# A change to a kernel

A Trainium2 kernel in Tile. Each change is traced through the code before it is run; then its result is given, and at the end why.

## The inputs

From the reference program:

~~~python
kernel_name = 'mk_decoder_postln_d2_seqx_r8_086ed8'
~~~

The reference program's inputs, by name, type and shape:

~~~text
x: float32 [32, 56, 128]
ctx_1024: float32 [32, 1500, 128]
L0_attn_wq: float32 [128, 128]
L0_attn_bq: float32 [128]
L0_attn_wk: float32 [128, 128]
L0_attn_bk: float32 [128]
L0_attn_wv: float32 [128, 128]
L0_attn_bv: float32 [128]
L0_attn_wo: float32 [128, 128]
L0_attn_bo: float32 [128]
L0_xattn_Wk: float32 [128, 128]
L0_xattn_Wv: float32 [128, 128]
L0_xattn_bv: float32 [128]
L0_xattn_Wq: float32 [128, 128]
L0_xattn_bq: float32 [128]
L0_xattn_Wo: float32 [128, 128]
L0_xattn_bo: float32 [128]
L0_ffn_w_up: float32 [8, 512, 128]
L0_ffn_w_down: float32 [8, 128, 512]
L0_ffn_b_up: float32 [8, 512]
L0_ffn_b_down: float32 [8, 128]
L0_ffn_w_router: float32 [8, 128]
L1_attn_ln_g: float32 [128]
L1_attn_ln_b: float32 [128]
L1_attn_mix_w: float32 [128, 1, 3]
L1_attn_mix_b: float32 [128]
L1_attn_Wi: float32 [128, 128]
L1_attn_bi: float32 [128]
L1_attn_Wsin: float32 [128, 32]
L1_attn_bsin: float32 [32]
L1_attn_Wd: float32 [128, 32]
L1_attn_bd: float32 [32]
L1_attn_Wsel: float32 [128, 32]
L1_attn_bsel: float32 [32]
L1_attn_Wso: float32 [32, 128]
L1_attn_bso: float32 [128]
L1_attn_Wg: float32 [128, 128]
L1_attn_bg: float32 [128]
L1_attn_Wout: float32 [128, 128]
L1_attn_bout: float32 [128]
L1_xattn_ln_gamma: float32 [128]
L1_xattn_ln_beta: float32 [128]
L1_xattn_w_q: float32 [128, 1024]
L1_xattn_w_kv: float32 [128, 2048]
L1_xattn_w_out: float32 [1024, 128]
L1_xattn_b_out: float32 [128]
L1_xattn_gate: float32 [1]
L1_ffn_shared_gate: float32 [256, 128]
L1_ffn_shared_up: float32 [256, 128]
L1_ffn_shared_down: float32 [128, 256]
L1_ffn_gate_w: float32 [8, 128, 256]
L1_ffn_up_w: float32 [8, 128, 256]
L1_ffn_down_w: float32 [8, 256, 128]
L1_ffn_router_w: float32 [8, 128]
L1_ffn_routing_bias: float32 [8]
~~~

## The kernel

This version passes the check below. Parts that the changes do not touch are left out, as marked.

~~~python
import math
from contextlib import ExitStack
import concourse.bass as bass
import concourse.tile as tile
from concourse import mybir
from concourse.masks import make_identity
from concourse._compat import with_exitstack
F32 = mybir.dt.float32
AF = mybir.ActivationFunctionType
ALU = mybir.AluOpType
AX = mybir.AxisListType
B, S, D, SK = 32, 56, 128, 1500
TP = 2 * S
NPAIR = B // 2
NJ = 2
G = 2 * NJ
T = NJ * TP
GROUPS = [[0], [1]] + [[p, p + 1] for p in range(2, NPAIR, 2)]
NG = len(GROUPS)
H0, DH0, WIN = 16, 8, 32
H1, DH1 = 16, 64
E = 8
U0, U1 = 512, 256
SD = 32
PK, CK = 125, 12
PSPLIT = 112
NS, CS = 3, 4
EPS = 1e-5
NEG = -1.0e30
SQ = [
    "wq0", "wk0", "wv0", "wo0", "xq0", "xk0", "xv0", "xo0", "wi1", "wg1", "wout1",
]
C_SIN = len(SQ) * D
C_DEC = C_SIN + SD
C_SEL = C_DEC + SD
C_R0 = C_SEL + SD
C_R1 = C_R0 + E
N_SQ = C_R1 + E
VEC = [
    "bq0", "bk0", "bv0", "xbq0", "xbv0", "lng1", "lnb1", "mixb1", "mw0", "mw1", "mw2",
    "bi1", "bg1", "bso1", "xg1", "xb1",
]
C_BUP = len(VEC)
N_VEC = C_BUP + E * U0 // D
SVEC = ["bsin1", "bdec1", "bsel1"]
ROW = ["bo0", "xbo0", "bout1", "xbo1"]
C_RB = len(ROW) * D
C_GATE = C_RB + E
N_ROW = C_GATE + 1
CYCLE = 1 / 2400
MATMUL_MIN, TRANSPOSE = 0.23, 0.145
PRE_US, POST_US, PAIR_US = 74.0, 31.0, 80.5
PROJECT_US = 3.6
BLOCKS = ((0, 512), (512, 384))
# ... lines 55 to 74 left out
):
    nc = tc.nc
    PSUM = bass.MemoryType.PSUM
    P = 128
    NQ = H1 * S
    const = ctx.enter_context(tc.tile_pool(name="const", bufs=1))
    p_s = ctx.enter_context(tc.tile_pool(name="p_s", bufs=3, space=PSUM))
    p_v = ctx.enter_context(tc.tile_pool(name="p_v", bufs=2, space=PSUM))
    p_t = ctx.enter_context(tc.tile_pool(name="p_t", bufs=1, space=PSUM))
    p_f = ctx.enter_context(tc.tile_pool(name="p_f", bufs=2, space=PSUM))
    dram = ctx.enter_context(tc.tile_pool(name="dram", bufs=1, space=bass.MemoryType.DRAM))
    place = {"aside": None}
    def bank(pool, tag):
        if pool is p_f and place["aside"]:
            pool, tag = p_s, "s"
        return pool.tile([P, 512], F32, tag=tag, name=tag)
    class Aside:
        def __init__(self, parts, thread):
            self.parts, self.thread = [[t, 0] for t in parts], thread
            self.slots, self.turn = {}, {}
        def tile(self, shape, tag, bufs):
            n = math.prod(shape[1:])
            if tag not in self.slots:
                self.slots[tag], self.turn[tag] = [], 0
                for _ in range(bufs):
                    part = next(p for p in self.parts if p[1] + n <= p[0].shape[1])
                    assert part is not self.parts[-1] or self.thread.over
                    self.slots[tag].append(part[0][:, part[1] : part[1] + n])
                    part[1] += n
            t = self.slots[tag][self.turn[tag]]
            self.turn[tag] = (self.turn[tag] + 1) % len(self.slots[tag])
            t = t[: shape[0]]
            if len(shape) == 3:
                t = t.rearrange("p (a b) -> p a b", a=shape[1])
            return t
    class Shelf:
        def __init__(self, name, bufs):
            self.pool, self.bufs = ctx.enter_context(tc.tile_pool(name=name, bufs=bufs)), bufs
        def tile(self, shape, dtype, tag, name, bufs=None):
            if place["aside"]:
                return place["aside"].tile(shape, tag, bufs or self.bufs)
            return self.pool.tile(shape, dtype, tag=tag, name=name, bufs=bufs or self.bufs)
    clock = {"pe": 0.0}
    def mm(ps, lhsT, rhs, start=True, stop=True):
        nc.tensor.matmul(ps, lhsT=lhsT, rhs=rhs, start=start, stop=stop)
        n = math.prod(rhs.shape[1:])
        k, m = lhsT.shape[0], math.prod(lhsT.shape[1:])
        part = 0.5 if k <= 32 else 0.25 if m <= 32 else 0.5 if m <= 64 else 1.0
        clock["pe"] += part * max(4 * n * CYCLE + 0.016, MATMUL_MIN)
    def tr(ps, in_):
        k = in_.shape[0]
        nc.tensor.transpose(ps, in_, ident[:k, :k])
        clock["pe"] += TRANSPOSE
    ident = const.tile([P, P], F32, name="ident")
    make_identity(nc, ident)
    sq = const.tile([P, N_SQ], F32, name="sq")
    nc.sync.dma_start(sq[:, : 4 * D], sq_w[:, : 4 * D])
    vec = const.tile([P, N_VEC], F32, name="vec")
    nc.sync.dma_start(vec, vecs)
    row = const.tile([P, N_ROW], F32, name="row")
    nc.sync.dma_start(row, rows.to_broadcast([P, N_ROW]))
    svec = const.tile([SD, len(SVEC)], F32, name="svec")
    nc.sync.dma_start(svec, svecs)
    wso = const.tile([SD, D], F32, name="wso")
    nc.sync.dma_start(wso, wso1)
    bdn = const.tile([E, D], F32, name="bdn")
    nc.sync.dma_start(bdn, bdn0)
    w_sh = const.tile([P, 3 * U1], F32, name="w_sh")
    m1 = const.tile([P, H1, D], F32, name="m1")
    n1 = const.tile([P, H1, D], F32, name="n1")
    cxN = [const.tile([PK, CK, D + 1], F32, name=f"cxN{i}") for i in range(2)]
    amN = [const.tile([PK, CK, D + 1], F32, name=f"amN{i}") for i in range(2)]
    amT = const.tile([P, CK * PK], F32, name="amT")
    for t in (*cxN, *amN):
        nc.gpsimd.memset(t[:, :, D : D + 1], 1.0)
    memT = [dram.tile([P, CK * PK], F32, tag=f"memT{b}", name=f"memT{b}") for b in range(B)]
    qo = [const.tile([P, 2, NQ], F32, name=f"qo{i}") for i in range(3)]
    qpad0 = const.tile([P, G, 64], F32, name="qpad")
    nc.gpsimd.memset(qpad0, 0.0)
    hp0 = const.tile([P, G, S + 2], F32, name="hp")
    nc.gpsimd.memset(hp0, 0.0)
    def load_context(t, b):
        rows_of = mem[b].rearrange("(p c) d -> p c d", p=PK)
        for lo, hi in ((0, PSPLIT), (PSPLIT, PK)):
            nc.sync.dma_start(t[lo:hi, :, :D], rows_of[lo:hi])
    def sqw(name):
        i = SQ.index(name)
        return sq[:, i * D : (i + 1) * D]
    def vcol(name):
        i = VEC.index(name)
        return vec[:, i : i + 1]
    def rowb(name):
        i = ROW.index(name)
        return row[:TP, i * D : (i + 1) * D]
    hmask = const.tile([P, H0], F32, name="hmask")
    nc.gpsimd.memset(hmask, 1.0)
    nc.gpsimd.affine_select(
        out=hmask, in_=hmask, compare_op=ALU.is_ge, fill=0.0, base=0,
        pattern=[[-DH0, H0]], channel_multiplier=1,
    )
    nc.gpsimd.affine_select(
        out=hmask, in_=hmask, compare_op=ALU.is_ge, fill=0.0, base=DH0 - 1,
        pattern=[[DH0, H0]], channel_multiplier=-1,
    )
    hmask4 = const.tile([P, 4], F32, name="hmask4")
    nc.vector.tensor_reduce(hmask4, hmask.rearrange("p (g r) -> p r g", g=4), AX.X, ALU.max)
    vmask = const.tile([P, 4, 32], F32, name="vmask")
    nc.gpsimd.memset(vmask, 1.0)
    for base, sign, op in ((0, 1, ALU.is_ge), (DH0 - 1, -1, ALU.is_ge)):
        nc.gpsimd.affine_select(
            out=vmask, in_=vmask, compare_op=op, fill=0.0, base=base,
            pattern=[[-sign * DH0, 4], [sign, 32]], channel_multiplier=0,
        )
    wmask = const.tile([TP, TP], F32, name="wmask")
    nc.gpsimd.memset(wmask, 0.0)
    for base, step, mult in ((WIN, -1, 1), (WIN, 1, -1)):
        nc.gpsimd.affine_select(
            out=wmask, in_=wmask, compare_op=ALU.is_ge, fill=NEG, base=base,
            pattern=[[step, TP]], channel_multiplier=mult,
        )
    nc.gpsimd.affine_select(
        out=wmask[:, :S], in_=wmask[:, :S], compare_op=ALU.is_ge, fill=NEG,
        base=S - 1, pattern=[[0, S]], channel_multiplier=-1,
    )
    nc.gpsimd.affine_select(
        out=wmask[:, S:], in_=wmask[:, S:], compare_op=ALU.is_ge, fill=NEG,
        base=-S, pattern=[[0, S]], channel_multiplier=1,
    )
    eid = const.tile([TP, NJ, E], F32, name="eid")
    nc.gpsimd.iota(
        eid, pattern=[[0, NJ], [1, E]], base=0, channel_multiplier=0,
        allow_small_or_imprecise_dtypes=True,
    )
    eid_far = const.tile([TP, NJ, E], F32, name="eid_far")
    nc.gpsimd.tensor_scalar(eid_far, eid, float(E), None, ALU.add)
    mhalf = const.tile([P, 1], F32, name="mhalf")
    nc.gpsimd.memset(mhalf, -0.5)
    tgate = const.tile([P, 1], F32, name="tgate")
    nc.scalar.activation(tgate, row[:, C_GATE : C_GATE + 1], AF.Tanh)
    gbias = const.tile([TP, D], F32, name="gbias")
    nc.gpsimd.tensor_scalar(gbias, rowb("xbo1"), tgate[:TP], None, ALU.mult)
    hbg = const.tile([P, 1], F32, name="hbg")
    nc.gpsimd.tensor_scalar(hbg, vcol("bg1"), 0.5, None, ALU.mult)
    hsv = const.tile([SD, len(SVEC)], F32, name="hsv")
    nc.gpsimd.tensor_scalar(hsv, svec, 0.5, None, ALU.mult)
    hwso = const.tile([SD, D], F32, name="hwso")
    nc.gpsimd.tensor_scalar(hwso, wso, 0.5, None, ALU.mult)
    def fold_heads(hw):
        for dst, a, b, sc in ((m1, 0, 1, DH1**-0.5), (n1, 2, 3, 1.0)):
            for q in range(2):
                for par in range(2):
                    ps = bank(p_v, "v")
                    r0 = par * DH1
                    for i in range(4):
                        mm(
                            ps[:, i * D : (i + 1) * D],
                            hw[r0 : r0 + DH1, a, 4 * q + i, :],
                            hw[r0 : r0 + DH1, b, 4 * q + i, :],
# ... lines 233 to 238 left out
    sbig = ctx.enter_context(tc.tile_pool(name="sbig", bufs=1))
    mid = Shelf("mid", 1)
    work = Shelf("work", 2)
    tiny = Shelf("tiny", 4)
    wst = ctx.enter_context(tc.tile_pool(name="wst", bufs=2))
    def here(tile, tag):
        return place["aside"].tile(tile.shape, tag, 1) if place["aside"] else tile
    def contexts_0():
        return amN if place["aside"] else cxN
    def wide_tile(tag, n=T, bufs=1):
        return work.tile([P, T], F32, tag=tag, name=tag, bufs=bufs)[:, :n]
    def tok_tile(tag, bufs=2):
        return work.tile([TP, D], F32, tag=tag, name=tag, bufs=bufs)
    def big_tile(i):
        return mid.tile([P, H0 * TP], F32, tag=f"big{i}", name=f"big{i}")
    def hidden_tile():
        return mid.tile([P, U0 // D, T], F32, tag="hT", name="hT", bufs=2)
    def pair(t, j):
        return t[:, j * TP : (j + 1) * TP]
    def linear(lhsT, rhs, n, m=P):
        ps = bank(p_f, "f")
        mm(ps[:m, :n], lhsT, rhs)
        return ps[:m, :n]
    def affine(out, in_, bias, scale=1.0):
        nc.scalar.activation(out, in_, AF.Identity, bias=bias, scale=scale)
    def transposed(tiles):
        ps = bank(p_f, "f")
        for j, t in enumerate(tiles):
            tr(pair(ps, j), t)
        return ps[:, : len(tiles) * TP]
    def to_features(tiles, tag):
        t = wide_tile(tag)[:, : len(tiles) * TP]
        nc.vector.tensor_copy(t, transposed(tiles))
        return t
    def moments(r):
        st = tiny.tile([TP, 6], F32, tag="st", name="st")
        nc.vector.bn_stats(st, r)
        mv = tiny.tile([TP, 2], F32, tag="mv", name="mv")
        nc.vector.bn_aggr(mv, st)
        return mv
    def scaled(r, mv, mul, add, tag, bufs=2):
        rs = tiny.tile([TP, 1], F32, tag="rs", name="rs")
        nc.gpsimd.tensor_scalar(rs, mv[:, 1:2], mul, add, ALU.mult, ALU.add)
        nc.gpsimd.tensor_tensor(rs, rs, mhalf[:TP], ALU.pow)
        y = tok_tile(tag, bufs)
        nc.vector.tensor_scalar(y, r, mv[:, 0:1], rs, ALU.subtract, ALU.mult)
        return y
    def normalize(r, tag, bufs=2):
        return scaled(r, moments(r), 1.0, EPS, tag, bufs)
    def normalize_twice(r, tag, bufs=2):
        mv = moments(r)
        h = scaled(r, mv, 1.0 + EPS, EPS * EPS, "h")
        return scaled(r, mv, 1.0, EPS, tag, bufs), h
    def plus(a, b, tag="r"):
        r = tok_tile(tag)
        nc.vector.tensor_tensor(r, a, b, ALU.add)
        return r
    def ahead(a, b, tag="res", bufs=2):
        r = tok_tile(tag, bufs)
        nc.gpsimd.tensor_tensor(r, a, b, ALU.add)
        return r
    obias = const.tile([TP, D], F32, name="obias")
    nc.vector.tensor_tensor(
        obias, linear(vcol("bv0").to_broadcast([P, TP]), sqw("wo0"), D, TP), rowb("bo0"), ALU.add
    )
    HOP, NORM, LOAD = 2.5, 6.0, 14.0
    def self_attention(xs):
        nj, nt = len(xs), len(xs) * TP
        xT = to_features(xs, "xT")
        res = [ahead(t, obias) for t in xs]
        yield HOP
        qT, kT, oT = wide_tile("qT0", nt), wide_tile("kT0", nt), wide_tile("oT0", nt)
        affine(qT, linear(sqw("wq0"), xT, nt), vcol("bq0"))
        yield 0
        affine(kT, linear(sqw("wk0"), xT, nt), vcol("bk0"))
        yield 0
        vs, kbs = [], []
        for j in range(nj):
            v = hidden_tile().rearrange("p u t -> p (u t)")[:TP, : H0 * 32]
            v = v.rearrange("p (h f) -> p h f", h=H0)
            nc.vector.tensor_tensor(
                v.rearrange("p (i r) f -> p i r f", i=4),
                linear(pair(xT, j), sqw("wv0"), D, TP)
                .rearrange("p (i f) -> p i f", i=4).unsqueeze(2).to_broadcast([TP, 4, 4, 32]),
                vmask[:TP].unsqueeze(1).to_broadcast([TP, 4, 4, 32]),
                ALU.mult,
            )
            kb = mid.tile([P, 4, TP], F32, tag="kb", name="kb", bufs=2)
            nc.gpsimd.tensor_tensor(
                kb,
                pair(kT, j).unsqueeze(1).to_broadcast([P, 4, TP]),
                hmask4.unsqueeze(2).to_broadcast([P, 4, TP]),
                ALU.mult,
            )
            vs.append(v)
            kbs.append(kb)
            yield HOP
        w = 4 * TP
        for j in range(nj):
            s = big_tile(0)[:TP]
            s3 = s.rearrange("p (h k) -> p h k", h=H0)
            mx = tiny.tile([TP, H0], F32, tag="mx16", name="mx16")
            for i0 in (0, 2):
                pss = []
                for i in (i0, i0 + 1):
                    r = slice(32 * i, 32 * i + 32)
                    ps = bank(p_f, "f")
                    mm(ps[:TP, :w], pair(qT, j)[r], kbs[j][r].rearrange("p h k -> p (h k)"))
                    pss.append(ps)
                for i, ps in zip((i0, i0 + 1), pss):
                    c = slice(4 * i, 4 * i + 4)
                    nc.vector.scalar_tensor_tensor(
                        s3[:, c, :],
                        ps[:TP, :w].rearrange("p (h k) -> p h k", h=4),
                        DH0**-0.5,
                        wmask.unsqueeze(1).to_broadcast([TP, 4, TP]),
                        ALU.mult, ALU.add,
                    )
                    nc.vector.tensor_reduce(mx[:, c], s3[:, c, :], AX.X, ALU.max)
                    nc.vector.tensor_tensor(
                        s3[:, c, :], s3[:, c, :],
                        mx[:, c].unsqueeze(2).to_broadcast([TP, 4, TP]), ALU.subtract,
                    )
                    nc.scalar.activation(
                        s[:, i * w : (i + 1) * w], s[:, i * w : (i + 1) * w], AF.Exp
                    )
                yield 0
            yield 2.5
            st = big_tile(1)[:TP]
            st3 = st.rearrange("p (h q) -> p h q", h=H0)
            for i in range(4):
                ps = bank(p_f, "f")
                for h in range(4):
                    tr(ps[:TP, h * TP : (h + 1) * TP], s3[:, 4 * i + h, :])
                nc.scalar.copy(st[:, i * w : (i + 1) * w], ps[:TP, :w])
                yield 0
            yield HOP
            pz = bank(p_f, "f")
            for r in range(4):
                for i in range(4):
                    mm(
                        pz[32 * i : 32 * i + 32, :TP], vmask[:TP, r, :], st3[:, 4 * i + r, :],
                        start=(r == 0), stop=(r == 3),
                    )
            po = bank(p_f, "f")
            for r in range(4):
                for i in range(4):
                    mm(
                        po[32 * i : 32 * i + 32, :TP], vs[j][:, 4 * i + r, :],
                        st3[:, 4 * i + r, :], start=(r == 0), stop=(r == 3),
                    )
            rz = work.tile([P, TP], F32, tag="o0", name="o0", bufs=1)
            nc.vector.reciprocal(rz, pz[:, :TP])
            nc.vector.tensor_tensor(pair(oT, j), po[:, :TP], rz, ALU.mult)
            yield HOP
        ys = []
        for j in range(nj):
            ys.append(normalize(plus(linear(pair(oT, j), sqw("wo0"), D, TP), res[j]), "y"))
            yield 0
        yield NORM
        return ys
    def load_x0(pp):
        cxN = contexts_0()
        for i in range(2):
            b = 2 * pp + i
            load_context(cxN[i], b)
    def cross_attention_0(xs, g):
        nj, nt, nb = len(xs), len(xs) * TP, 2 * len(xs)
        cxN, qpad = contexts_0(), here(qpad0, "qpad")[:, :nb]
        xT = to_features(xs, "xT")
        res = [ahead(t, rowb("xbo0")) for t in xs]
        yield HOP
        qp, oT, vT = wide_tile("qT0", nt), wide_tile("oT0", nt), wide_tile("kT0", nt)
        affine(qp, linear(sqw("xq0"), xT, nt), vcol("xbq0"))
        yield HOP
        nc.scalar.mul(
            qpad[:, :, :S],
            linear(sqw("xk0"), qp, nt).rearrange("p (b s) -> p b s", b=nb),
            1.0 / math.sqrt(D),
        )
        w = CS * PK
        for p in range(nj):
            cxT = [big_tile(i) for i in range(2)]
            for i in range(2):
                for k in range(NS):
                    ps = bank(p_f, "f")
                    for c in range(CS):
                        tr(ps[:, c * PK : (c + 1) * PK], cxN[i][:, k * CS + c, :D])
                    copy = nc.vector.tensor_copy if k == 1 else nc.scalar.copy
                    copy(cxT[i][:, k * w : (k + 1) * w], ps[:, :w])
                    yield 0
                nc.sync.dma_start(memT[2 * GROUPS[g][p] + i], cxT[i][:, : CK * PK])
            yield 0.4
            pr = cxT[0]
            mx = tiny.tile([P, NS], F32, tag="mx", name="mx")
            for k in range(NS):
                ps = bank(p_f, "f")
                for i in range(2):
                    mm(
                        ps[64 * i : 64 * i + 64, :w], qpad[:, 2 * p + i, :],
                        cxT[i][:, k * w : (k + 1) * w],
                    )
                nc.scalar.copy(pr[:, k * w : (k + 1) * w], ps[:, :w])
                nc.vector.tensor_reduce(
                    mx[:, k : k + 1], pr[:, k * w : (k + 1) * w], AX.X, ALU.max
                )
                yield 0
            nm = tiny.tile([P, 1], F32, tag="nm", name="nm")
            nc.vector.tensor_reduce(nm, mx, AX.X, ALU.max, negate=True)
            for k in range(NS):
                nc.scalar.activation(
                    pr[:, k * w : (k + 1) * w], pr[:, k * w : (k + 1) * w], AF.Exp, bias=nm
                )
            yield 5.0
            pt = cxT[1][:PK, : CK * P].rearrange("p (c q) -> p c q", c=CK)
            for k in range(NS):
                ps = bank(p_f, "f")
                for c in range(CS):
                    lo = (k * CS + c) * PK
                    tr(ps[:PK, c * P : (c + 1) * P], pr[:, lo : lo + PK])
                copy = nc.scalar.copy if k == 1 else nc.vector.tensor_copy
                copy(
                    pt[:, k * CS : (k + 1) * CS, :],
                    ps[:PK].rearrange("p (c q) -> p c q", c=CS),
                )
                yield 0
            yield 0.8
            po = bank(p_f, "f")
            for c in range(CK):
                for i in range(2):
                    mm(
                        po[64 * i : 64 * i + 64, : D + 1], pt[:, c, 64 * i : 64 * i + 64],
                        cxN[i][:, c, :], start=(c == 0), stop=(c == CK - 1),
                    )
            rz = tiny.tile([P, 1], F32, tag="rz", name="rz")
            nc.vector.reciprocal(rz, po[:, D : D + 1])
            o = work.tile([P, D], F32, tag="ao0", name="ao0")
            nc.scalar.activation(o, po[:, :D], AF.Copy, scale=rz)
            if p + 1 < nj:
                load_x0(GROUPS[g][p + 1])
            elif 1 < g < NG - 1:
                load_x0(GROUPS[g + 1][0])
            yield 2.5
            ps = bank(p_f, "f")
            tr(ps[:, :P], o)
            nc.vector.tensor_copy(
                pair(oT, p).rearrange("p (b s) -> p b s", b=2),
                ps[:, :P].rearrange("p (b s) -> p b s", b=2)[:, :, :S],
            )
            yield LOAD if p + 1 < nj else HOP
        affine(vT, linear(sqw("xv0"), oT, nt), vcol("xbv0"))
        yield HOP
        ys = []
        for j in range(nj):
            ys.append(normalize(plus(linear(pair(vT, j), sqw("xo0"), D, TP), res[j]), "y"))
            yield 0
        yield NORM
        return ys
    def top2(lg):
        nj = lg.shape[1]
        def col(tag):
            return tiny.tile([TP, nj], F32, tag=tag, name=tag, bufs=2)
        def all_(tag):
            return tiny.tile([TP, nj, E], F32, tag=tag, name=tag, bufs=2)
        def wide_of(c):
            return c.unsqueeze(2).to_broadcast([TP, nj, E])
        picks = []
        for n in range(2):
            m = col(f"m{n}")
            nc.vector.tensor_reduce(m, lg, AX.X, ALU.max)
            eq = all_("eq")
            nc.vector.tensor_tensor(eq, lg, wide_of(m), ALU.is_equal)
            nc.vector.scalar_tensor_tensor(eq, eq, -float(E), eid_far[:, :nj], ALU.mult, ALU.add)
            first = col("first")
            nc.vector.tensor_reduce(first, eq, AX.X, ALU.min)
            hot = all_(f"hot{n}")
            nc.vector.tensor_tensor(hot, eid[:, :nj], wide_of(first), ALU.is_equal)
            if n == 0:
                rest = all_("rest")
                nc.vector.scalar_tensor_tensor(rest, hot, NEG, lg, ALU.mult, ALU.add)
                lg = rest
            picks.append((m, hot))
        return picks
    def mix(picks, weights):
        nj = weights[0].shape[1]
        w = tiny.tile([TP, nj, E], F32, tag="wmix", name="wmix", bufs=2)
        t = tiny.tile([TP, nj, E], F32, tag="wtmp", name="wtmp", bufs=2)
        for dst, (_, hot), p in zip((w, t), picks, weights):
            nc.vector.tensor_tensor(dst, hot, p.unsqueeze(2).to_broadcast([TP, nj, E]), ALU.mult)
        nc.vector.tensor_tensor(w, w, t, ALU.add)
        return w
    def router(xT, c0, nj=NJ):
        ps = bank(p_f, "f")
        for j in range(nj):
            mm(ps[:TP, j * E : (j + 1) * E], pair(xT, j), sq[:, c0 : c0 + E])
        return ps[:TP, : nj * E].rearrange("p (j e) -> p j e", j=nj)
    def down(hT, w, nu, j):
        ps = bank(p_f, "f")
        for u in range(nu):
            mm(
                ps[:TP, :D], pair(hT[:, u, :], j), w[:, u * D : (u + 1) * D],
                start=(u == 0), stop=(u == nu - 1),
            )
        return ps[:TP, :D]
    def experts_0(xs):
        nj, nt = len(xs), len(xs) * TP
        nu = U0 // D
        def weights(e):
            wu = wst.tile([P, U0], F32, tag="w0", name="wu0", bufs=4)
            nc.sync.dma_start(wu, wup0[:, e * U0 : (e + 1) * U0])
            wd = wst.tile([P, U0], F32, tag="w0", name="wd0", bufs=4)
            nc.sync.dma_start(wd, wdn0[:, e * U0 : (e + 1) * U0])
            return wu, wd
        ws = weights(0)
        xT = to_features(xs, "xT")
        yield HOP
        lg = tiny.tile([TP, nj, E], F32, tag="lg", name="lg", bufs=2)
        nc.vector.tensor_copy(lg, router(xT, C_R0, nj))
        picks = top2(lg)
        p1 = tiny.tile([TP, nj], F32, tag="p1", name="p1", bufs=2)
        p2 = tiny.tile([TP, nj], F32, tag="p2", name="p2", bufs=2)
        nc.vector.tensor_tensor(p2, picks[1][0], picks[0][0], ALU.subtract)
        nc.scalar.activation(p2, p2, AF.Exp)
        nc.vector.tensor_scalar_add(p1, p2, 1.0)
        nc.vector.reciprocal(p1, p1)
        nc.vector.tensor_tensor(p2, p2, p1, ALU.mult)
        w = mix(picks, (p1, p2))
# ... lines 566 to 568 left out
        for e in range(E + 1):
            last = (ws, hT)
            if e < E:
                if e > 0:
                    ws = nxt
                if e + 1 < E:
                    nxt = weights(e + 1)
                hT = hidden_tile()[:, :, :nt]
                for u in range(nu):
                    nc.scalar.activation(
                        hT[:, u, :], linear(ws[0][:, u * D : (u + 1) * D], xT, nt), AF.Gelu,
                        bias=vec[:, C_BUP + e * nu + u : C_BUP + e * nu + u + 1],
                    )
                    yield 0
            if e == 0:
                wT = work.tile([E, T], F32, tag="wT", name="wT", bufs=1)[:, :nt]
                ps = bank(p_f, "f")
                for j in range(nj):
                    tr(pair(ps[:E], j), w[:, j, :])
                nc.vector.tensor_copy(wT, ps[:E, :nt])
                yield HOP
                for j in range(nj):
                    acc.append(plus(linear(pair(wT, j), bdn, D, TP), xs[j], "acc"))
            else:
                for j in range(nj):
                    nc.vector.scalar_tensor_tensor(
                        acc[j], down(last[1], last[0][1], nu, j),
                        w[:, j, e - 1 : e], acc[j], ALU.mult, ALU.add,
                    )
                    yield 0
        return acc
    def recurrent_mixer(both):
        nj, nt, nb = len(both), len(both) * TP, 2 * len(both)
        hp = hp0[:, :nb]
        res, hs = [], [h for _, h in both]
        for t, _ in both:
            r = tok_tile("res")
            nc.vector.scalar_tensor_tensor(r, t, 2.0, rowb("bout1"), ALU.mult, ALU.add)
            res.append(r)
        yield NORM
        affine(
            hp[:, :, 1 : S + 1], transposed(hs).rearrange("p (b s) -> p b s", b=nb),
            vcol("lnb1"), vcol("lng1"),
        )
        mT = wide_tile("xT", nt)
        m3 = mT.rearrange("p (b s) -> p b s", b=nb)
        nc.vector.tensor_scalar(
            m3, hp[:, :, 0:S], vcol("mw0"), vcol("mixb1"), ALU.mult, ALU.add
        )
        for k in (1, 2):
            nc.vector.scalar_tensor_tensor(
                m3, hp[:, :, k : k + S], vcol(f"mw{k}"), m3, ALU.mult, ALU.add
            )
        yield 2.8
        small = big_tile(0)[:SD]
        def state_in(c0, scale, bias, i):
            t = small[:, i * nt : (i + 1) * nt]
            nc.scalar.activation(
                t, linear(sq[:, c0 : c0 + SD], mT, nt, SD), AF.Tanh, bias=bias[:, i : i + 1],
                scale=scale,
            )
            return t
# ... lines 631 to 635 left out
        yield 0
        u, g = wide_tile("kT0", nt), wide_tile("qT0", nt)
        nc.scalar.activation(u, linear(sqw("wi1"), mT, nt), AF.Tanh, bias=vcol("bi1"))
        new = small[:, 3 * nt : 4 * nt]
        nc.vector.tensor_scalar(new, dec, -0.5, 0.5, ALU.mult, ALU.add)
        nc.vector.tensor_tensor(new, new, xst, ALU.mult)
        nc.vector.tensor_scalar(dec, dec, 0.5, 0.5, ALU.mult, ALU.add)
        nc.vector.memset(dec.rearrange("p (b s) -> p b s", b=nb)[:, :, 0:1], 0.0)
        sta = xst
        nc.vector.tensor_tensor_scan(sta, dec, new, 0.0, ALU.mult, ALU.add)
        nc.vector.scalar_tensor_tensor(sta, sel, 1.0, sta, ALU.add, ALU.mult)
        yield 0
        nc.scalar.activation(g, linear(sqw("wg1"), mT, nt), AF.Tanh, bias=hbg, scale=0.5)
        yield 2.5
        z = wide_tile("oT0", nt)
        nc.vector.scalar_tensor_tensor(
            z, linear(hwso, sta, nt), vcol("bso1"), u, ALU.add, ALU.subtract
        )
        nc.vector.scalar_tensor_tensor(z, g, 1.0, z, ALU.add, ALU.mult)
        nc.vector.scalar_tensor_tensor(z, z, 0.5, u, ALU.mult, ALU.add)
        yield 2.2
        ys = []
        for j in range(nj):
            ys.append(
                normalize_twice(plus(linear(pair(z, j), sqw("wout1"), D, TP), res[j]), "y")
            )
            yield 0
# ... lines 663 to 665 left out
    def query_input(both, g):
        nt = len(both) * TP
        for pp, (t, _) in zip(GROUPS[g], both):
            res1[pp] = ahead(t, gbias, "res1", 4)
        hs = [h for _, h in both]
        xT = wide_tile("xT", nt)
        affine(xT, transposed(hs), vcol("xb1"), vcol("xg1"))
        return xT
    def queries_1(xT, g):
        pairs = GROUPS[g]
        nt, nb = len(pairs) * TP, 2 * len(pairs)
        while not projected(pairs[-1] - 3):
            yield None
        for i in range(H1 // 2):
            ps = bank(p_f, "f")
            for k in range(2):
                mm(ps[:, k * nt : (k + 1) * nt], m1[:, 2 * i + k, :], xT)
            src = ps[:, : 2 * nt].rearrange("p (h b s) -> p b h s", h=2, b=nb)
            for j, pp in enumerate(pairs):
                dst = qo[pp % 3][:, :, 2 * i * S : (2 * i + 2) * S]
                copy = nc.scalar.copy if j else nc.vector.tensor_copy
                copy(
                    dst.rearrange("p b (h s) -> p b h s", h=2),
                    src[:, 2 * j : 2 * j + 2],
# ... lines 690 to 692 left out
    def projected(pp):
        return pp < 0 or pp in done
    def experts_1(xs):
        nu, nj = U1 // D, len(xs)
        n = nj * TP
        def weights(e):
            t = wst.tile([P, 3 * U1], F32, tag="w1", name="w1", bufs=3)
            for i, w in enumerate((gate1, up1, down1)):
                nc.sync.dma_start(t[:, i * U1 : (i + 1) * U1], w[:, e * U1 : (e + 1) * U1])
            return t
        xT = to_features(xs, "pxT")
        yield HOP
        lg = tiny.tile([TP, nj, E], F32, tag="lg", name="lg", bufs=2)
        nc.vector.tensor_tensor(
            lg, router(xT, C_R1, nj),
            row[:TP, C_RB : C_RB + E].unsqueeze(1).to_broadcast([TP, nj, E]), ALU.add,
        )
        nc.scalar.activation(lg, lg, AF.Exp, scale=-1.0)
        nc.vector.tensor_scalar_add(lg, lg, 1.0)
        nc.vector.reciprocal(lg, lg)
        picks = top2(lg)
        p1 = tiny.tile([TP, nj], F32, tag="p1", name="p1", bufs=2)
        p2 = tiny.tile([TP, nj], F32, tag="p2", name="p2", bufs=2)
        nc.vector.tensor_tensor(p2, picks[0][0], picks[1][0], ALU.add)
        nc.vector.reciprocal(p2, p2)
        nc.vector.tensor_scalar_mul(p2, p2, 0.5)
        nc.vector.tensor_tensor(p1, picks[0][0], p2, ALU.mult)
# ... lines 720 to 724 left out
        for e in range(E + 2):
            last = (ws, hT)
            if e <= E:
# ... lines 728 to 731 left out
                hT = mid.tile([P, nu, T], F32, tag="h1", name="h1", bufs=2)[:, :, :n]
                pg, pu = bank(p_f, "f"), bank(p_f, "f")
                for ps, lo in ((pg, 0), (pu, U1)):
                    for u in range(nu):
                        c = lo + u * D
                        mm(ps[:, u * n : (u + 1) * n], ws[:, c : c + D], xT)
                th = mid.tile([P, nu * T], F32, tag="th", name="th")[:, : nu * n]
                nc.scalar.activation(th, pg[:, : nu * n], AF.Tanh, scale=0.5)
# ... lines 740 to 764 left out
    def load_x(g):
        xs = []
        for pp in GROUPS[g]:
            t = tok_tile("xin", 4)
            nc.sync.dma_start(t, x[pp * TP : (pp + 1) * TP, :])
            xs.append(t)
        return xs
    xin = {}
    def behind_experts(acc, g):
        xs = yield from recurrent_mixer([normalize_twice(a, "y") for a in acc])
        xT = query_input(xs, g)
        yield HOP
        yield from queries_1(xT, g)
    def pre(g):
        if g == 1:
            yield from behind_experts(early.pop("acc"), 1)
            return
        xs = xin.pop(g)
        if g + 1 < NG:
            xin[g + 1] = load_x(g + 1)
        xs = yield from self_attention(xs)
        xs = yield from cross_attention_0(xs, g)
        acc = yield from experts_0(xs)
        yield NORM
        yield from behind_experts(acc, g)
    early = {}
    def opening(g):
        xs = load_x(g)
        load_x0(GROUPS[g][0])
        yield 0
        xs = yield from self_attention(xs)
        xs = yield from cross_attention_0(xs, g)
# ... lines 797 to 815 left out
    def post(k):
        xs, t0 = [], k * T
        for pp in (2 * k, 2 * k + 1):
# ... lines 819 to 827 left out
            yT = work.tile([P, TP], F32, tag="yT", name="yT")
# ... lines 829 to 845 left out
    def attention():
# ... lines 847 to 850 left out
        for i in range(len(blocks) + 2):
            cur = None
            if i < len(blocks):
# ... lines 854 to 857 left out
                s = sbig.tile([P, CK, n], F32, tag=f"s{n}", name=f"s{n}")[:PK]
                m = mid.tile([P, 2, 512], F32, tag="m", name="m")[:PK, :, :n]
# ... lines 860 to 914 left out
    def load_attended(b):
        load_context(amN[b % 2], b)
    def load_attended_T(b):
        nc.sync.dma_start(amT, memT[b])
    def maxima(blk, m):
        nt = blk[2] // P
        ps = bank(p_t, "t")
        for t in range(nt):
            tr(ps[:, t * PK : (t + 1) * PK], m[:, 0, t * P : (t + 1) * P])
        nm = tiny.tile([P, 4], F32, tag="nm1", name="nm1", bufs=2)
        nc.vector.tensor_reduce(
            nm[:, :nt], ps[:, : nt * PK].rearrange("p (t k) -> p t k", t=nt), AX.X, ALU.max,
            negate=True,
        )
        return nm
    def spread(blk, nm):
        n = blk[2]
        ps = bank(p_t, "t")
        for t in range(n // P):
            tr(ps[:PK, t * P : (t + 1) * P], nm[:, t : t + 1].to_broadcast([P, PK]))
        nb = mid.tile([PK, 512], F32, tag="nb", name="nb")[:, :n]
        nc.scalar.copy(nb, ps[:PK, :n])
        return nb
    def probabilities(blk, nb):
        _, _, n, s = blk
        def part(k):
            c = s[:, 3 * k : 3 * k + 3, :]
            nc.vector.tensor_tensor(
                c, c, nb.unsqueeze(1).to_broadcast([PK, 3, n]), ALU.add
            )
            nc.scalar.activation(c, c, AF.Exp)
        return [lambda k=k: part(k) for k in range(4)]
    def values(blk, t):
        b, _, _, s = blk
        po = bank(p_v, "v")
# ... lines 950 to 956 left out
        rz = tiny.tile([P, 1], F32, tag="rz1", name="rz1")
        nc.vector.reciprocal(rz, po[:, D : D + 1])
        o = work.tile([P, D], F32, tag="ao", name="ao", bufs=5)
        nc.scalar.activation(o, po[:, :D], AF.Copy, scale=rz)
        yield o
    def outputs(old):
        (b, q0, n, _), os = old
        ps = bank(p_t, "t")
        for t, o in enumerate(os):
            tr(ps[:, t * P : (t + 1) * P], o)
        nc.vector.tensor_copy(qo[(b // 2) % 3][:, b % 2, q0 : q0 + n], ps[:, :n])
        if q0 and b % 2:
            attended.add(b // 2)
    class Thread:
        def __init__(self, gen, aside=None):
            self.gen, self.spent, self.at, self.over = gen, 0.0, 0.0, False
            self.aside = aside
        def step(self):
            t0 = clock["pe"]
            place["aside"] = self.aside
            try:
                lat = next(self.gen)
            except StopIteration:
                lat, self.over = 0, True
            place["aside"] = None
            self.spent += clock["pe"] - t0
            self.at = clock["pe"] + (lat or 0)
            return lat is not None
        def drain(self, *others):
            while not self.over:
                if not self.step():
                    for o in others:
                        if not o.over:
                            o.step()
    flat = sbig.tile([P, CK, 512], F32, tag="s512", name="s512")
    flat = flat.rearrange("p c n -> p (c n)")
    room = sbig.tile([P, CK, 384], F32, tag="s384", name="s384")
    n_hw = 4 * H1 // 2 * D
    hw = flat[:, :n_hw].rearrange("p (a i d) -> p a i d", a=4, i=H1 // 2)
    spare = mid.tile([P, 2, 512], F32, tag="m", name="m")
# ... lines 997 to 1013 left out
        for t, at in ((leader, 0), (folding, 12), (follower, 6)):
# ... lines 1015 to 1023 left out
    def until(th, us):
        while not th.over and th.at <= clock["pe"] and th.spent < us:
            if not th.step():
                break
    def finish(th):
        while not th.over:
            if not th.step():
                for i, o in enumerate([o for o in posts if not o.over][:2]):
                    if i == 0 or o.spent < PROJECT_US:
                        o.step()
# ... lines 1034 to 1045 left out
        at = main.spent / PAIR_US
# ... lines 1047 to 1067 left out
    def units(w):
        e, u, d = w.shape
        return w.reshape(e, u // D, D, d).transpose(2, 0, 1, 3).reshape(D, -1)
    def heads(w):
        return w.reshape(H1 // 2, 2 * DH1, D).transpose(1, 0, 2)
# ... lines 1073 to 1087 left out
    row = [
        a["L0_attn_bo"], a["L0_xattn_bo"], a["L1_attn_bout"], a["L1_xattn_b_out"],
        a["L1_ffn_routing_bias"], a["L1_xattn_gate"],
    ]
# ... lines 1092 to 1127 left out
def kernel(**inputs):
# ... lines 1129 to 1132 left out
    for name, a in _packed(inputs).items():
        arrays[f"in_{name}_dram"] = a
        args.append(nc.dram_tensor(f"in_{name}_dram", a.shape, F32, kind="ExternalInput").ap())
    args.append(nc.dram_tensor("out_0_dram", (B * S, D), F32, kind="ExternalOutput").ap())
# ... lines 1137 to 1141 left out
~~~

## The check

Each version is built for the chip and then run in the instruction-level simulator with its race detector on. The run must end, and the outputs must be finite and agree with the reference within bounds. A version can fail by a data race, a semaphore race, a deadlock, NaN or inf, wrong values, a read of memory that it has not written, or a refusal by the build. The simulator fills memory that was never written with NaN and refuses most reads of bytes that still belong to an earlier tile. Tile gives a tile its slot at its first write; tiles of one tag take their slots in the order in which the code first writes them, while other ready work may be reordered; a deadlock over slots is found when the kernel is built.

## Change 1, to the kernel above

~~~diff
--- before.py
+++ after.py
@@ -178,28 +178,31 @@
     )
     hmask4 = const.tile([P, 4], F32, name="hmask4")
     nc.vector.tensor_reduce(hmask4, hmask.rearrange("p (g r) -> p r g", g=4), AX.X, ALU.max)
-    vmask = const.tile([P, 4, 32], F32, name="vmask")
+    vmask = const.tile([TP, 2, 32], F32, name="vmask")
     nc.gpsimd.memset(vmask, 1.0)
-    for base, sign, op in ((0, 1, ALU.is_ge), (DH0 - 1, -1, ALU.is_ge)):
+    lower = const.tile([TP, 2, 32], F32, name="lower")
+    nc.gpsimd.memset(lower, 1.0)
+    for t, first in ((vmask, 0), (lower, 1)):
+        for base, sign in ((-first * DH0, 1), ((first + 1) * DH0 - 1, -1)):
+            nc.gpsimd.affine_select(
+                out=t, in_=t, compare_op=ALU.is_ge, fill=0.0, base=base,
+                pattern=[[-sign * 2 * DH0, 2], [sign, 32]], channel_multiplier=0,
+            )
+    for t, base, mult in ((vmask, S - 1, -1), (lower, -S, 1)):
         nc.gpsimd.affine_select(
-            out=vmask, in_=vmask, compare_op=op, fill=0.0, base=base,
-            pattern=[[-sign * DH0, 4], [sign, 32]], channel_multiplier=0,
+            out=t, in_=t, compare_op=ALU.is_ge, fill=0.0, base=base,
+            pattern=[[0, 2], [0, 32]], channel_multiplier=mult,
         )
-    wmask = const.tile([TP, TP], F32, name="wmask")
+    nc.gpsimd.tensor_tensor(vmask, vmask, lower, ALU.add)
+    wmask = const.tile([P, S], F32, name="wmask")
     nc.gpsimd.memset(wmask, 0.0)
-    for base, step, mult in ((WIN, -1, 1), (WIN, 1, -1)):
-        nc.gpsimd.affine_select(
-            out=wmask, in_=wmask, compare_op=ALU.is_ge, fill=NEG, base=base,
-            pattern=[[step, TP]], channel_multiplier=mult,
-        )
-    nc.gpsimd.affine_select(
-        out=wmask[:, :S], in_=wmask[:, :S], compare_op=ALU.is_ge, fill=NEG,
-        base=S - 1, pattern=[[0, S]], channel_multiplier=-1,
-    )
-    nc.gpsimd.affine_select(
-        out=wmask[:, S:], in_=wmask[:, S:], compare_op=ALU.is_ge, fill=NEG,
-        base=-S, pattern=[[0, S]], channel_multiplier=1,
-    )
+    for b in range(2):
+        for base, step, mult in ((WIN, -1, 1), (WIN, 1, -1)):
+            nc.gpsimd.affine_select(
+                out=wmask[64 * b : 64 * b + 64], in_=wmask[64 * b : 64 * b + 64],
+                compare_op=ALU.is_ge, fill=NEG, base=base,
+                pattern=[[step, S]], channel_multiplier=mult,
+            )
     eid = const.tile([TP, NJ, E], F32, name="eid")
     nc.gpsimd.iota(
         eid, pattern=[[0, NJ], [1, E]], base=0, channel_multiplier=0,
@@ -303,92 +306,124 @@
     )
     HOP, NORM, LOAD = 2.5, 6.0, 14.0
     def self_attention(xs):
-        nj, nt = len(xs), len(xs) * TP
-        xT = to_features(xs, "xT")
+        nj, nt, nb = len(xs), len(xs) * TP, 2 * len(xs)
+        n_s, n_t = H0 * S, H0 // 2 * P
+        sa, sta = big_tile(0), big_tile(1)
+        xd = sta[:, n_t : n_t + 2 * nt].rearrange("p (b r s) -> p b r s", b=nb, r=2)
+        nc.vector.tensor_copy(
+            xd,
+            transposed(xs).rearrange("p (b s) -> p b s", b=nb)
+            .unsqueeze(2).to_broadcast([P, nb, 2, S]),
+        )
+        xT = xd[:, :, 0, :]
         res = [ahead(t, obias) for t in xs]
         yield HOP
-        qT, kT, oT = wide_tile("qT0", nt), wide_tile("kT0", nt), wide_tile("oT0", nt)
-        affine(qT, linear(sqw("wq0"), xT, nt), vcol("bq0"))
+        qpad = here(qpad0, "qpad")[:, :nb]
+        kT, oT = wide_tile("kT0", nt), wide_tile("oT0", nt)
+        affine(
+            qpad[:, :, :S],
+            linear(sqw("wq0"), xT, nt).rearrange("p (b s) -> p b s", b=nb), vcol("bq0"),
+        )
         yield 0
         affine(kT, linear(sqw("wk0"), xT, nt), vcol("bk0"))
         yield 0
         vs, kbs = [], []
         for j in range(nj):
-            v = hidden_tile().rearrange("p u t -> p (u t)")[:TP, : H0 * 32]
-            v = v.rearrange("p (h f) -> p h f", h=H0)
+            v = hidden_tile().rearrange("p u t -> p (u t)")[:TP, : 2 * H0 // 2 * 32]
+            v = v.rearrange("p (i r f) -> p i r f", i=8, r=2)
+            ps = bank(p_f, "f")
+            for b in range(2):
+                xb = xd[:, 2 * j + b].rearrange("p r s -> p (r s)")
+                mm(ps[:TP, b * D : (b + 1) * D], xb, sqw("wv0"))
             nc.vector.tensor_tensor(
-                v.rearrange("p (i r) f -> p i r f", i=4),
-                linear(pair(xT, j), sqw("wv0"), D, TP)
-                .rearrange("p (i f) -> p i f", i=4).unsqueeze(2).to_broadcast([TP, 4, 4, 32]),
-                vmask[:TP].unsqueeze(1).to_broadcast([TP, 4, 4, 32]),
+                v,
+                ps[:TP, : 2 * D].rearrange("p (i f) -> p i f", i=8)
+                .unsqueeze(2).to_broadcast([TP, 8, 2, 32]),
+                vmask.unsqueeze(1).to_broadcast([TP, 8, 2, 32]),
                 ALU.mult,
             )
             kb = mid.tile([P, 4, TP], F32, tag="kb", name="kb", bufs=2)
+            kb = kb.rearrange("p r t -> p (r t)").rearrange("p (b r k) -> p b r k", b=2, r=4)
             nc.gpsimd.tensor_tensor(
                 kb,
-                pair(kT, j).unsqueeze(1).to_broadcast([P, 4, TP]),
-                hmask4.unsqueeze(2).to_broadcast([P, 4, TP]),
+                pair(kT, j).rearrange("p (b k) -> p b k", b=2)
+                .unsqueeze(2).to_broadcast([P, 2, 4, S]),
+                hmask4.unsqueeze(1).unsqueeze(3).to_broadcast([P, 2, 4, S]),
                 ALU.mult,
             )
             vs.append(v)
             kbs.append(kb)
             yield HOP
-        w = 4 * TP
+        w = 4 * S
         for j in range(nj):
-            s = big_tile(0)[:TP]
+            s = sa[:, j * n_s : (j + 1) * n_s]
             s3 = s.rearrange("p (h k) -> p h k", h=H0)
-            mx = tiny.tile([TP, H0], F32, tag="mx16", name="mx16")
-            for i0 in (0, 2):
-                pss = []
-                for i in (i0, i0 + 1):
+            mx = tiny.tile([P, H0], F32, tag="mx16", name="mx16")
+            pss = []
+            for q in range(2):
+                ps = bank(p_f, "f")
+                for i in (2 * q, 2 * q + 1):
                     r = slice(32 * i, 32 * i + 32)
-                    ps = bank(p_f, "f")
-                    mm(ps[:TP, :w], pair(qT, j)[r], kbs[j][r].rearrange("p h k -> p (h k)"))
-                    pss.append(ps)
-                for i, ps in zip((i0, i0 + 1), pss):
-                    c = slice(4 * i, 4 * i + 4)
-                    nc.vector.scalar_tensor_tensor(
-                        s3[:, c, :],
-                        ps[:TP, :w].rearrange("p (h k) -> p h k", h=4),
-                        DH0**-0.5,
-                        wmask.unsqueeze(1).to_broadcast([TP, 4, TP]),
-                        ALU.mult, ALU.add,
-                    )
-                    nc.vector.tensor_reduce(mx[:, c], s3[:, c, :], AX.X, ALU.max)
-                    nc.vector.tensor_tensor(
-                        s3[:, c, :], s3[:, c, :],
-                        mx[:, c].unsqueeze(2).to_broadcast([TP, 4, TP]), ALU.subtract,
-                    )
-                    nc.scalar.activation(
-                        s[:, i * w : (i + 1) * w], s[:, i * w : (i + 1) * w], AF.Exp
-                    )
-                yield 0
-            yield 2.5
-            st = big_tile(1)[:TP]
-            st3 = st.rearrange("p (h q) -> p h q", h=H0)
-            for i in range(4):
+                    for b in range(2):
+                        mm(
+                            ps[64 * b : 64 * b + 64, (i % 2) * w : (i % 2 + 1) * w],
+                            qpad[r, 2 * j + b, :],
+                            kbs[j][r, b].rearrange("p r k -> p (r k)"),
+                        )
+                pss.append(ps)
+            for q, ps in enumerate(pss):
+                c = slice(8 * q, 8 * q + 8)
+                nc.vector.scalar_tensor_tensor(
+                    s3[:, c, :],
+                    ps[:, : 2 * w].rearrange("p (h k) -> p h k", h=8),
+                    DH0**-0.5,
+                    wmask.unsqueeze(1).to_broadcast([P, 8, S]),
+                    ALU.mult, ALU.add,
+                )
+                nc.vector.tensor_reduce(mx[:, c], s3[:, c, :], AX.X, ALU.max)
+                nc.vector.tensor_tensor(
+                    s3[:, c, :], s3[:, c, :],
+                    mx[:, c].unsqueeze(2).to_broadcast([P, 8, S]), ALU.subtract,
+                )
+                nc.scalar.activation(
+                    s[:, q * 2 * w : (q + 1) * 2 * w], s[:, q * 2 * w : (q + 1) * 2 * w], AF.Exp
+                )
+            yield 0
+        yield 2.5
+        for j in range(nj):
+            s = sa[:, j * n_s : (j + 1) * n_s]
+            st = sta[:TP, :n_t]
+            st3 = st.rearrange("p (h q) -> p h q", h=H0 // 2)
+            for i in range(2):
                 ps = bank(p_f, "f")
                 for h in range(4):
-                    tr(ps[:TP, h * TP : (h + 1) * TP], s3[:, 4 * i + h, :])
-                nc.scalar.copy(st[:, i * w : (i + 1) * w], ps[:TP, :w])
+                    c = (4 * i + h) * 2 * S
+                    tr(ps[:TP, h * P : (h + 1) * P], s[:, c : c + 2 * S])
+                nc.scalar.copy(st[:, i * 512 : (i + 1) * 512], ps[:TP])
                 yield 0
             yield HOP
             pz = bank(p_f, "f")
-            for r in range(4):
+            for r in range(2):
                 for i in range(4):
                     mm(
-                        pz[32 * i : 32 * i + 32, :TP], vmask[:TP, r, :], st3[:, 4 * i + r, :],
-                        start=(r == 0), stop=(r == 3),
+                        pz[32 * i : 32 * i + 32, :P], vmask[:, r, :], st3[:, 2 * i + r, :],
+                        start=(r == 0), stop=(r == 1),
                     )
             po = bank(p_f, "f")
-            for r in range(4):
-                for i in range(4):
-                    mm(
-                        po[32 * i : 32 * i + 32, :TP], vs[j][:, 4 * i + r, :],
-                        st3[:, 4 * i + r, :], start=(r == 0), stop=(r == 3),
-                    )
+            for b in range(2):
+                for r in range(2):
+                    for i in range(4):
+                        mm(
+                            po[32 * i : 32 * i + 32, b * S : (b + 1) * S],
+                            vs[j][:, 4 * b + i, r, :],
+                            st3[:, 2 * i + r, 64 * b : 64 * b + S],
+                            start=(r == 0), stop=(r == 1),
+                        )
             rz = work.tile([P, TP], F32, tag="o0", name="o0", bufs=1)
-            nc.vector.reciprocal(rz, pz[:, :TP])
+            nc.vector.reciprocal(
+                rz.rearrange("p (b s) -> p b s", b=2),
+                pz[:, :P].rearrange("p (b s) -> p b s", b=2)[:, :, :S],
+            )
             nc.vector.tensor_tensor(pair(oT, j), po[:, :TP], rz, ALU.mult)
             yield HOP
         ys = []
~~~

### Trace

1. The hunks in order.
- Hunk 1a: `vmask` shrinks to `[TP, 2, 32]`; a new const tile `lower`; six GpSimd `affine_select`s and one add.
- Hunk 1b: `wmask` becomes `[P, S]`, built per 64-partition half.
- Hunk 2a: `sa`, `sta` take tags big0, big1 once per call; `xd` sits in `sta` at columns 1024 and up; `xT` is a strided view of it.
- Hunk 2b: queries go into `qpad` (64 columns per batch); `v` is `[TP, 8, 2, 32]` from two matmuls in one `p_f` bank; `kb` is re-viewed as `(b r k)`.
- Hunk 2c: score matmuls, two values of `i` per `p_f` bank, two banks per `j`; softmax over 8 heads at a time.
- Hunk 2d: transposes of head pairs into `sta[:TP, :1024]`; `pz`, `po` groups of length 2; `rz` written through a view.

2. Masks. The keep rule is base + multiplier·p + pattern ≥ 0. For `vmask` (first=0): −16r+f ≥ 0 and 7+16r−f ≥ 0, so f lies in [16r, 16r+7]; then 55−p ≥ 0 keeps p ≤ 55. For `lower` (first=1): f lies in [16r+8, 16r+15], with p ≥ 56. After the add, rows 0..55 select head 2r of a 32-feature block and rows 56..111 select head 2r+1. Both tiles are memset before any select.
`wmask` halves start at partitions 0 and 64 and keep |p−k| ≤ 32. That is right for the upper half only if p counts from the slice start; the Trainium skill does not say which origin `affine_select` uses, so this point stays open.

3. Shapes and writers. `big_tile` holds 16·112 = 1792 columns. `n_s` = 896, so j=1 ends at 1792. `n_t` = 1024, and `xd` takes 2·nt = 448 columns for nj=2, ending at 1472. `xd` is the first write of `sta`; `st` is columns 0..1023, disjoint from it. `v` takes 2·16//2·32 = 512 of 896 columns in an hT slot, equal to 8·2·32. `kb` is 448 = 2·4·56.
Both big tags have bufs=1 and are now allocated once per call, and their last readers (the transposes, the `po` matmuls) precede the `big_tile` calls of `cross_attention_0`. No slot cycle shows in the printed lines.

4. Padding of `qpad`. `affine` writes `qpad[:, :, :S]`, while the score matmul reads `qpad[r, 2*j+b, :]`, all 64 columns. For `qpad0`, columns 56..63 come from `nc.gpsimd.memset(qpad0, 0.0)`. When `place["aside"]` is set, `here` returns a slice of a borrowed tile under tag "qpad" with one slot; whoever writes that padding lies in the left-out lines, and it is not guessed at. Zero padding gives scores of 0 plus `wmask`; row 63 keeps k ≥ 31, so its maximum is finite.

5. Values path. `xb` holds batch 2j+b twice, 112 columns, so `ps[:TP, b*D:(b+1)*D]` has that batch's V on rows 0..55 and again on 56..111. Index 4b+i of `v` is feature block i of batch b. The transpose of `s[:, c:c+112]` puts heads 2h' and 2h'+1 on those same two row ranges, with 128 padded queries as columns. `st3[:, 2*i+r]` holds heads 4i+2r and 4i+2r+1, which agrees with the mask of step 2. Columns 64b..64b+55 pick batch b's queries. The arithmetic is consistent.

6. Accumulation bits. `pz`: r=0 starts quadrants 0..3, and r=1 adds in each. `po`: for b=0, r=0 starts columns 0..55 and r=1 adds; only then does b=1, r=0 start and clear the bank's bits on that quadrant. The Trainium skill, "PSUM — Partial Sum Buffer", states that a start clears bits and not data, so b=0's finished sums survive. All these matmuls have K=112 from partition 0, a single row tile. `rz` reads `pz` columns 0..55 and 64..119, all written.

7. Score matmuls, run by hand for j=0, q=0, one bank `ps`, w=224.
- i=0, b=0: operands on partitions 0..31; output partitions 0..63, columns 0..223.
- i=0, b=1: operands 0..31; output partitions 64..127, columns 0..223.
- i=1, b=0: operands 32..63; output partitions 0..63, columns 224..447.
- i=1, b=1: operands 32..63; output partitions 64..127, columns 224..447.
For q=1 the operands sit on 64..95 (i=2) and 96..127 (i=3), again within one bank. The Trainium skill, "TensorE: Matmul & The Clock Gate", ties the row tile to the operands' start partition and says K=32 matmuls in distinct row groups run concurrently. So i=0 and i=1 are different row tiles, and the first and third matmuls both write quadrants 0 and 1 of the same bank.

8. Does anything separate those two writes? They are on one engine with disjoint columns, and neither reads the other's output, so no data dependency joins them. Between them stands only the i=0, b=1 matmul. All of their inputs (`qpad`, `kbs[j]`) are ready before the first one issues. Matmuls start and finish in order, but that does not stop them overlapping. Tile serialises same-bank pairs across two engines; two TensorE instructions get queue order only. The Trainium skill, "PSUM — Partial Sum Buffer", states that different row tiles must not access one bank at once, that software has to synchronise them, and that disjoint columns do not help. The removed code called `bank(p_f, "f")` inside the loop over `i`, giving each row tile its own bank; the new code moves that call out to the loop over `q`. The separation went with it. The pair recurs for every q, every j and every group, the first time in the opening call.

9. Remaining places. `p_f` has bufs=2 and `pss` holds two tiles, both consumed before the `yield 0`. The softmax reads `ps[:, :448]` on all 128 partitions, which the four matmuls cover. Each VectorE op has at most one PSUM input, and two SBUF inputs start at partition 0. GpSimd touches only SBUF. `tr` of a `[128, 112]` slice uses `ident[:128, :128]`, and four outputs fill 512 columns, one bank. SBUF use falls: `wmask` drops from 448 to 224 bytes per partition, and `vmask` plus `lower` equal the old 512.

10. Weighing. The unordered row-tile writes of steps 7 and 8 are present on every schedule and arise at the first score matmuls, before any output is compared. The padding of an aside `qpad` would be read at the same place, but that depends on unseen lines and is only possible. The origin question of step 2 could at worst produce wrong values later. The forecast is a PSUM bank conflict between the i=0 and i=1 matmuls, reported as a data race; a build-time refusal of the same pair is the less likely form.

Verdict before the run: it fails with a data race (chance of passing: 10 in 100).

### Result

The version failed with a data race.

~~~text
PsumBankConflict: PSUM bank conflict (core 0): PE WRITE(f_248) and the earlier PE WRITE(f_248) both use PSUM bank 7, partitions 0-31, and nothing orders them: the earlier instruction is PE instruction #7 and engine PE is only synchronized with PE instructions through #4. PSUM collision: two Tensor Engine matmuls from different row tiles (stationary operands at SBUF partitions 0 and 32, tiling mode 32x64) write the same PSUM bank quadrant (partitions 0-63 and 0-63) without ordering. The PE array runs different row tiles of one tiling mode concurrently; on trn2 this is NRT error 1004 (PSUM_COLLISION) at 4 or more fp32 columns per matmul and silently wrong sums at 1-2 columns.
Prior Instruction I-249 :  PE Matmult wait:S[Pool_49]>=35 out=[dt.float32@f_248_set:[[512, 64], [1, 224]]] in=[dt.float32@kb_245_set:[[448, 32], [1, 224]], dt.float32@qpad_136_set:[[256, 32], [1, 64]]] start_tensor_calc=True stop_tensor_calc=True tile_size=(32, 64) tile_position=(0, 0) 
Current Instruction I-251 :  PE Matmult out=[dt.float32@f_248_set+224:[[512, 64], [1, 224]]] in=[dt.float32@kb_245_set+14336:[[448, 32], [1, 224]], dt.float32@qpad_136_set+8192:[[256, 32], [1, 64]]] start_tensor_calc=True stop_tensor_calc=True tile_size=(32, 64) tile_position=(32, 0) 
~~~

## Trying a fix

Steps 7 and 8 found it. Earlier I-249 is i=0, b=0 (`kb`, `qpad` from partition 0); current I-251 is i=1, b=0 (from partition 32, columns from 224), both in f_248. A repair can give each row tile its own bank.

~~~diff
--- before.py
+++ after.py
@@ -360,33 +360,33 @@
             s3 = s.rearrange("p (h k) -> p h k", h=H0)
             mx = tiny.tile([P, H0], F32, tag="mx16", name="mx16")
-            pss = []
             for q in range(2):
-                ps = bank(p_f, "f")
+                pss = []
                 for i in (2 * q, 2 * q + 1):
                     r = slice(32 * i, 32 * i + 32)
+                    ps = bank(p_f, "f")
                     for b in range(2):
                         mm(
-                            ps[64 * b : 64 * b + 64, (i % 2) * w : (i % 2 + 1) * w],
+                            ps[64 * b : 64 * b + 64, :w],
                             qpad[r, 2 * j + b, :],
                             kbs[j][r, b].rearrange("p r k -> p (r k)"),
                         )
-                pss.append(ps)
-            for q, ps in enumerate(pss):
-                c = slice(8 * q, 8 * q + 8)
-                nc.vector.scalar_tensor_tensor(
-                    s3[:, c, :],
-                    ps[:, : 2 * w].rearrange("p (h k) -> p h k", h=8),
-                    DH0**-0.5,
-                    wmask.unsqueeze(1).to_broadcast([P, 8, S]),
-                    ALU.mult, ALU.add,
-                )
-                nc.vector.tensor_reduce(mx[:, c], s3[:, c, :], AX.X, ALU.max)
-                nc.vector.tensor_tensor(
-                    s3[:, c, :], s3[:, c, :],
-                    mx[:, c].unsqueeze(2).to_broadcast([P, 8, S]), ALU.subtract,
-                )
-                nc.scalar.activation(
-                    s[:, q * 2 * w : (q + 1) * 2 * w], s[:, q * 2 * w : (q + 1) * 2 * w], AF.Exp
-                )
+                    pss.append(ps)
+                for i, ps in zip((2 * q, 2 * q + 1), pss):
+                    c = slice(4 * i, 4 * i + 4)
+                    nc.vector.scalar_tensor_tensor(
+                        s3[:, c, :],
+                        ps[:, :w].rearrange("p (h k) -> p h k", h=4),
+                        DH0**-0.5,
+                        wmask.unsqueeze(1).to_broadcast([P, 4, S]),
+                        ALU.mult, ALU.add,
+                    )
+                    nc.vector.tensor_reduce(mx[:, c], s3[:, c, :], AX.X, ALU.max)
+                    nc.vector.tensor_tensor(
+                        s3[:, c, :], s3[:, c, :],
+                        mx[:, c].unsqueeze(2).to_broadcast([P, 4, S]), ALU.subtract,
+                    )
+                    nc.scalar.activation(
+                        s[:, i * w : (i + 1) * w], s[:, i * w : (i + 1) * w], AF.Exp
+                    )
             yield 0
         yield 2.5
~~~

Each bank now receives matmuls of one row tile only, and its next user waits for the VectorE read. Two `p_f` banks are live at once, as many as before, and both are read before the next two are written. Heads 4i to 4i+3 still land at columns i·224, so the arithmetic is unchanged. What remains is what the first stop hid: the origin of the upper `wmask` half, and the padding of the aside `qpad`, which rests on left-out lines. Chance of passing: 80 in 100.

The patched version passed the check.

The run confirms the cure: separate banks remove the collision (the patched version was not run on a chip). It gives up the 8-head width of the softmax; only `scalar_tensor_tensor` needed 4 heads. Matmuls of `i=2`, `i=3` now wait for slots. The forecast's "both are read before the next two are written" is too strong: each slot waits for its own reader. No printed place needs the same repair.

## Why change 1 failed

The deciding rule is that matmuls from different row tiles of one tiling mode must not write one bank and quadrant without ordering. It comes from the message and from the PSUM page of the Trainium skill cited in step 8. Before the change, `bank(p_f, "f")` inside the loop over `i` protected these lines.

A chip would be harmed too: that page reports error 1004 at 4 or more fp32 columns per matmul, and these write 224 (not run on a chip).

The trace in hindsight. Steps 7 and 8 decided it, and they hold.

Step 4 left the aside `qpad` padding open because of left-out lines, and "the first time in the opening call" in step 8 rests partly on them. The message does not name the call. Its `qpad` row length of 256 matches `qpad0`.

The patched version keeps the `wmask` construction and the 64-column `qpad` read, and it passed. The doubts of steps 2 and 4 are therefore settled for the simulator only. The first message came from the run, which rules out the build refusal that step 10 held less likely.

To carry over. When a change packs several matmuls into one PSUM tile, list for each the start partition of its operands and the quadrants it writes. Matmuls from different row tiles of one tiling mode on the same quadrant need separate banks or an ordering, even at disjoint columns.
